# A change to a kernel

A Trainium2 kernel in raw Bass. Each change is traced through the code before it is run; then its result is given, and at the end why.

## The inputs

From the reference program:

~~~python
kernel_name = 'mk_gps_d1_gnn_r8_08c565'
~~~

The reference program's inputs, by name, type and shape:

~~~text
x: float32 [6250, 256]
src: int32 [100000]
dst: int32 [100000]
edge_attr_64: float32 [100000, 64]
node_vec1: float32 [6250, 1]
L0_gnn_W_self: float32 [256, 256]
L0_gnn_W_func: float32 [256, 256]
L0_gnn_W_att: float32 [1, 576]
L0_mix_Wq: float32 [256, 256]
L0_mix_bq: float32 [256]
L0_mix_Wk: float32 [256, 256]
L0_mix_bk: float32 [256]
L0_mix_Wv: float32 [256, 256]
L0_mix_bv: float32 [256]
L0_mix_Wo: float32 [256, 256]
L0_mix_bo: float32 [256]
L0_mix_W1: float32 [256, 1024]
L0_mix_b1: float32 [1024]
L0_mix_W2: float32 [1024, 256]
L0_mix_b2: float32 [256]
L0_mix_ln1_g: float32 [256]
L0_mix_ln1_b: float32 [256]
L0_mix_ln2_g: float32 [256]
L0_mix_ln2_b: float32 [256]
L0_ffn_router_w1: float32 [256, 128]
L0_ffn_router_b1: float32 [128]
L0_ffn_router_w2: float32 [128, 6]
L0_ffn_router_b2: float32 [6]
L0_ffn_expert_w1: float32 [6, 256, 256]
L0_ffn_expert_b1: float32 [6, 256]
L0_ffn_expert_w2: float32 [6, 256, 256]
L0_ffn_expert_b2: float32 [6, 256]
L0_ffn_expert_w3: float32 [6, 256, 256]
L0_ffn_expert_b3: float32 [6, 256]
~~~

## The kernel

This version passes the check below. Parts that the changes do not touch are left out, as marked.

~~~python
from contextlib import ExitStack
import concourse.bass as bass
from concourse import mybir
F32 = mybir.dt.float32
I32 = mybir.dt.int32
U32 = mybir.dt.uint32
BF16 = mybir.dt.bfloat16
F32R = mybir.dt.float32r
ALU = mybir.AluOpType
ACT = mybir.ActivationFunctionType
AX = mybir.AxisListType
N, D = 6250, 256
E, ED = 100000, 64
R = 125
GROUP = 2 * R
GROUPS = N // GROUP
BLOCKS = N // R
PAIRS = E // (2 * R)
STEPS = 450
QS, CS = 75, 6
JS = 2 * CS
LROW = CS * 2 * R
LPAD = -(-(LROW + 2) // 16) * 16
FF = 1024
# ... lines 25 to 32 stand in the diff
CHUNK = 32
SPLIT = 112
ATTRS = 3
AIN = [(GROUPS + ATTRS - 1 - k) // ATTRS for k in range(ATTRS)]
# ... lines 37 to 44 stand in the diff
BIG = 1e30
EPS = 1e-5
ROUND = 12582912.0
T = 256
PARTS = (10, 9, 6)
# ... lines 50 to 59 left out
    def did(self, ins):
        ins.then_inc(self.sem, 1)
        self.k += 1
    def settle(self):
        self.eng.wait_ge(self.sem, self.group * self.per + self.k)
    def end(self):
        assert self.k == self.per, (self.k, self.per)
def freed(eng, sem, count):
    if not (isinstance(count, int) and count <= 0):
        eng.wait_ge(sem, count)
# ... lines 70 to 74 left out
def build(nc, x, src, dst, attr, wselfT, wfuncT, wfunc, att_nodes, att_edge, wq, wk, wv, wo, w1, w2,
# ... lines 76 to 78 left out
    with ctx:
        def sb(name, shape, dt=F32, stack=ctx):
            return stack.enter_context(nc.sbuf_tensor(name, shape, dt))
        sems = {}
        def s(name):
            if name not in sems:
                sems[name] = ctx.enter_context(nc.semaphore(name))
            return sems[name]
        xn_rows = nc.dram_tensor("xn_rows", (N, D), F32).ap()
# ... lines 88 to 95 stand in the diff
        sorted_d = [nc.dram_tensor(f"sorted_d{p}", (n * (GROUPS - 1) * 128, D), F32).ap() for p, n in enumerate(FILLS)]
        y_d = [nc.dram_tensor(f"y_d{p}", (T * n, D), F32).ap() for p, n in enumerate(TILES)]
        def rows_of(t, g):
            v = t.rearrange("(g j p) d -> g p j d", j=2, p=R)
            return v[bass.ds(g, 1)].rearrange("g p j d -> (g p) j d")
        ident = sb("ident", [128, 128])
# ... lines 102 to 107 left out
        iota_h = sb("iota_h", [R, HIS])
        ones_row = sb("ones_row", [1, 128])
# ... lines 110 to 114 left out
        rb1_c = sb("rb1_c", [128, 1])
# ... lines 116 to 128 stand in the diff
        def early(k, n=LROW):
            return acc[0:QS, k * (LROW + 4):k * (LROW + 4) + n]
        src_i, dst_i, src_f, dst_f, rel_l = early(0).bitcast(I32), early(1).bitcast(I32), early(2), early(3), early(4)
# ... lines 132 to 138 stand in the diff
        ew_n = acc[:, after_s2:after_s2 + E // R]
        after_ew = after_s2 + E // R
        p_exp = acc[:, after_ew:after_ew + 2 * D].rearrange("p (j n) -> p j n", j=2)
        p_phi = [acc[:, after_ew + (1 + k) * 2 * D:after_ew + (2 + k) * 2 * D].rearrange("p (j n) -> p j n", j=2)
                 for k in range(2)]
        tabs = sb("tabs", [QS, 8, CS])
        tab_i = sb("tab_i", [QS, 2, CS], I32)
# ... lines 146 to 152 left out
        work = sb("work", [128, 16 * 512])
        def w(k, shape, n=1):
            v = work[0:shape[0], 512 * k:512 * (k + n)]
            size = 1
            for a in shape[1:]:
                size *= a
            v = v[:, 0:size]
            if len(shape) == 3:
                v = v.rearrange("p (a b) -> p a b", a=shape[1])
            return v
# ... lines 163 to 184 stand in the diff
        per = work[0:R, 512 * 14:512 * 16]
        rden, have = per[:, 0:BLOCKS], per[:, 50:100]
        mv_b = per[:, 100:200].rearrange("p (b k) -> p b k", k=2)
        lnv_b, rstd_b, std_b = per[:, 200:250], per[:, 250:300], per[:, 300:350]
# ... lines 189 to 201 left out
        st = sb("st", [R, 2, 6])
# ... lines 203 to 207 left out
        wexp = sb("wexp", [128, 2 * ZS * (D + 1)])
        assert 3 * EXPERTS * 2 * D <= 2 * ZS * (D + 1)
# ... lines 210 to 217 stand in the diff
        w1_s = sb("w1_s", [128, 2, FF], stack=place)
# ... lines 219 to 222 left out
        a_rel = sb("a_rel", [R, QS, JS], stack=place)
# ... lines 224 to 230 stand in the diff
        place.close()
        place = ExitStack()
# ... lines 233 to 235 left out
        c_self, c_xn, c_x2 = ([w(2 * a, [R, 2, D]), w(2 * a + 1, [R, 2, D])] + [g_all[0:R, 3 + 2 * a + k] for k in range(2)]
# ... lines 237 to 243 left out
        bank = [ctx.enter_context(nc.psum_tensor(f"bank{i}", [128, 512], F32)) for i in range(8)]
        def pt(b):
            return bank[b][:, 0:2 * GROUP].rearrange("p (c n) -> p c n", c=2)
        def pr_(b):
            return bank[b][0:R, :].rearrange("p (j n) -> p j n", j=2)
# ... lines 249 to 261 left out
        def last_blocks():
# ... lines 263 to 269 stand in the diff
                sp.dma_start(dst_, src_).then_inc(s(sem), 16)
            def load_rows(sem, dst_, src_):
                for a, b in ((0, SPLIT), (SPLIT, R)):
                    sp.dma_start(dst_[a:b], src_[a:b]).then_inc(s(sem), 16)
# ... lines 274 to 283 left out
            load("w_in", wfunc_s[:], cols(wfunc))
# ... lines 285 to 291 stand in the diff
            sp.wait_ge(s("small_out"), 16)
            load("blk_in", blk_row[:], blk_d[None, :])
            attr_v = attr.rearrange("(p c k) f -> c p k f", p=R, k=CHUNK)
            def attr_in(c):
                freed(sp, s("attr_used"), c - ATTRS + 1)
                load_rows(f"third_in{c % ATTRS}", attr_s[:, c % ATTRS], attr_v[c])
# ... lines 298 to 308 stand in the diff
                sp.wait_ge(s("normed"), g + 1)
                load_rows(f"rows_out{g % LN}", rows_of(xn_rows, g), n_x[g % LN])
                if g > 1:
# ... lines 312 to 319 stand in the diff
                    sp.wait_ge(s("lr_done"), 2)
# ... lines 321 to 341 stand in the diff
            load("w2_in", w2_s[:], cols(w2))
# ... lines 343 to 347 left out
            for k in range(6):
                load("w2_in", rv[:, k, :], rowvecs[k:k + 1, :].to_broadcast([R, D]))
# ... lines 350 to 356 stand in the diff
                sp.wait_ge(s(f"tiles_out{k}"), 16 * TOUT[k])
# ... lines 358 to 444 left out
        def _(pool):
# ... lines 446 to 459 left out
            pool.affine_select(out=bm, in_=bm, compare_op=ALU.is_ge, fill=0.0, base=HEAD - 1,
                               pattern=[[HEAD, 128 // HEAD], [0, HEAD]],
                               channel_multiplier=-1).then_inc(s("consts"), 1)
            pool.iota(iota_r[:], [[1, R]], base=0, channel_multiplier=0, **iota).then_inc(s("consts"), 1)
            pool.iota(iota_e[:], [[1, EXPERTS]], base=0, channel_multiplier=0, **iota).then_inc(s("consts"), 1)
            pool.memset(ones[:], 1.0).then_inc(s("consts"), 1)
            pool.memset(zeros, 0.0).then_inc(s("consts"), 1)
# ... lines 467 to 473 stand in the diff
                for d_, s_ in ((src_i, src), (dst_i, dst)):
                    pool.indirect_dma_start(d_[:, c * 2 * R:(c + 1) * 2 * R], None,
                                            s_.rearrange("(t e) -> t e", e=2 * R), at).then_inc(s("sd_in"), 16)
            pool.wait_ge(s("w_in"), 16 * LOADS_EARLY)
            def attr_times(c):
                h = c % ATTRS
                pool.wait_ge(s(f"third_in{h}"), 32 * (c // ATTRS + 1))
                pool.tensor_tensor(attr_s[:, h], attr_s[:, h], awe[:, None, :].to_broadcast([R, CHUNK, ED]),
# ... lines 482 to 493 stand in the diff
                pool.tensor_tensor(
                    away[:, p % HS, :].rearrange("p (j n) -> p j n", n=HIS),
                    iota_h[:, None, :].to_broadcast([R, JS, HIS]),
                    a_hi[:, p:p + 1, :].rearrange("p a j -> p j a").to_broadcast([R, JS, HIS]),
                    ALU.subtract).then_inc(s("away"), 1)
            for k in range(LN):
                pool.wait_ge(s(f"rows_out{k}"), 32 * GIN[k])
            for p in range(HS):
                away_of(p)
# ... lines 503 to 507 left out
                                        ).then_inc(s("ew_in"), 16)
# ... lines 509 to 516 stand in the diff
                z = n % ZS
# ... lines 518 to 524 stand in the diff
                step_rows(n)
            pool.wait_ge(s("soft_v"), 3)
            for k0, k1 in ((0, 2), (3, 5)):
                pool.memset(acc[:, k0 * (LROW + 4):k1 * (LROW + 4)], 0.0).then_inc(s("soft_in"), 1)
# ... lines 529 to 545 stand in the diff
                pool.wait_ge(s("normed"), GROUPS + 2 * (GROUP0[p] + PARTS[p]))
                for b in blocks_of_part(p):
                    for k in range(2):
                        pool.indirect_dma_start(sorted_d[p], bass.IndirectOffsetOnAxis(ap=rt_i[:, b, k:k + 1], axis=0),
                                                accv[:, b, 0:D], None).then_inc(s(f"sent{p}"), 16)
# ... lines 551 to 565 left out
        def _(pe):
            def mm(o, l, r, first, last_, **kw):
                return pe.matmul(o, l, r, start=first, stop=last_, **kw)
# ... lines 569 to 573 left out
            last.then_inc(s("tab_ps"), 1)
            pe.wait_ge(s("tab_v"), 1)
# ... lines 576 to 606 stand in the diff
                pe.wait_ge(s("p1_v"), 2 * g + j + 1)
                for c in range(2):
                    last = mm(bank[7][:, c * 129:(c + 1) * 129], p_phi[g % 2][:, j, c * 128:(c + 1) * 128],
                              p_v[g % 2][j][:, c, :], False, False, skip_group_check=True)
# ... lines 611 to 620 stand in the diff
            mm(bank[7][:, 0:258], zeros[:, 0:128], zeros[:, 0:258], True, False, skip_group_check=True)
            for i in range(GROUPS + 3):
# ... lines 623 to 649 stand in the diff
                    pe.wait_ge(s("lr_oh"), q + 1)
                    freed(pe, s("masked"), 4 * (q - HS + 1))
# ... lines 652 to 658 stand in the diff
                                  s2_p[:, bass.ds(q + j // 2 * QS, 1), :].rearrange("p a k -> p (a k)"), True, True)
# ... lines 660 to 774 left out
# ... lines 775 to 795 stand in the diff
# ... lines 796 to 812 left out
            def ranks(p):
                n = 2 * PARTS[p] * EXPERTS
                pe.wait_ge(s("r_dve"), 3 * p + 3)
                pe.wait_ge(s("have"), 2)
                mm(bank[6][0:R, 280:280 + n], tri[:], r_m[:, 0:n], True, False)
                mm(bank[6][0:R, 280:280 + n], ones[:], r_cum[:, 0:n], False, True)
# ... lines 819 to 828 stand in the diff
# ... lines 829 to 872 left out
            def layer3(k):
# ... lines 874 to 876 left out
                for j in range(2):
                    for c in range(2):
                        last = mm(ph(6 + k % 2)[:, j, :], g_h2[k % 2][:, c, j * 128:(j + 1) * 128],
# ... lines 880 to 887 stand in the diff
# ... lines 888 to 896 left out
        def _(act):
# ... lines 898 to 903 left out
            def n_rstd(g):
                m, l, r = (mv, lnv, rstd) if g % 2 == 0 else (mv2, lnv2, rstd2)
                act.wait_ge(s("var"), 2 * g + 2)
                act.activation(l[:], m[:, :, 1], ACT.Ln, bias=eps_c[:]).then_inc(s("ln"), 1)
                act.wait_ge(s("ln"), g + 1)
                act.activation(r[:], l[:], ACT.Exp, scale=-0.5).then_inc(s("rstd"), 1)
# ... lines 910 to 926 stand in the diff
                act.activation(p_v[g % 2][j][:, :, 0:128], kv[:, D:2 * D].rearrange("p (c n) -> p c n", c=2),
                               ACT.Copy).then_inc(s("p1_v"), 1)
                act.wait_ge(s("p1_exp"), 4 * g + 2 * j + 1)
                act.activation(kv[:, 0:D], kv[:, 0:D], ACT.Relu).then_inc(s("p1_exp"), 1)
            act.wait_ge(s("v_ones"), 4)
            for i in range(GROUPS + 3):
                if i < GROUPS:
                    n_rstd(i)
# ... lines 935 to 943 stand in the diff
# ... lines 944 to 993 left out
            act.activation(t_l, e_l, ACT.Exp).then_inc(s("p_exp"), 1)
            m_norm(0)
            m_turn(0)
# ... lines 997 to 1009 stand in the diff
            def norm_copy(g):
                act.wait_ge(s("c_T1"), g + 1)
                freed(act, s("c_rh_ps"), g - 1)
                act.activation(c_xT[g % 2], pt(1), ACT.Copy).then_inc(s("c_xT"), 1)
            def router_relu(g):
                act.wait_ge(s("c_rh_ps"), g + 1)
                freed(act, s("c_lg_ps"), g - 1)
                act.activation(c_rh[g % 2], bank[3 + 4 * (g % 2)][:, 0:GROUP], ACT.Relu,
                               bias=rb1_c[:]).then_inc(s("c_rh"), 1)
            def route_exp(p):
                n = 2 * PARTS[p]
                act.wait_ge(s("r_dve"), 3 * p + 1)
                act.activation(r_pr[:, 0:n * EXPERTS], r_pr[:, 0:n * EXPERTS], ACT.Exp).then_inc(s("r_act"), 1)
# ... lines 1023 to 1030 stand in the diff
                    norm_copy(i - 2)
# ... lines 1032 to 1078 left out
        def _(v):
# ... lines 1080 to 1114 left out
            v.tensor_tensor(tab_t[:, 1, :], tab_t[:, 1, :], iota_t[:], ALU.add).then_inc(s("tab_v"), 1)
# ... lines 1116 to 1127 left out
            t.did(v.tensor_scalar(tabs[:, 4, :], tabs[:, 2, :], float(R), None, ALU.mult))
# ... lines 1129 to 1135 stand in the diff
                                ALU.add).then_inc(s("attr_used"), 1)
            def kv_phi(g):
# ... lines 1138 to 1145 stand in the diff
                t.did(v.tensor_copy(dst_f, dst_i))
                t.settle()
                for c in range(CS):
                    e_ = slice(c * 2 * R, (c + 1) * 2 * R)
                    ins = v.tensor_scalar(rel_l[:, e_], dst_f[:, e_], tabs[:, 4, c:c + 1], None, ALU.subtract)
# ... lines 1151 to 1157 left out
                v.tensor_scalar(hi_l, hi_l, ROUND, -ROUND, ALU.add, ALU.add).then_inc(s("l_done"), 1)
                v.wait_ge(s("l_done"), 3)
                v.scalar_tensor_tensor(lr_l[:, 0, :], hi_l, -float(LO), src_f, ALU.mult, ALU.add).then_inc(s("lr_done"), 1)
                v.tensor_copy(lr_l[:, 1, :], rel_l).then_inc(s("lr_done"), 1)
            def index_columns(a):
                v.wait_ge(s("a_ps"), a + 1)
# ... lines 1164 to 1170 stand in the diff
                t.did(v.tensor_tensor(reset[:, 1:LROW], dst_f[:, 1:LROW], dst_f[:, 0:LROW - 1], ALU.not_equal))
# ... lines 1172 to 1181 left out
            for g in range(GROUPS + 3):
                if g + 1 < GROUPS:
# ... lines 1184 to 1194 stand in the diff
# ... lines 1195 to 1198 left out
            def parts(whole, part, sem):
                for k in range(PART):
                    v.tensor_copy(part(k), whole(0)).then_inc(s(sem), 1)
                    if k < PART - 1:
                        v.wait_ge(s(sem), k + 1)
                        t.did(v.tensor_copy(whole(1), part(k)))
# ... lines 1205 to 1218 stand in the diff
                v.wait_ge(s("away"), n + 1)
# ... lines 1220 to 1232 left out
            def selected(n):
                h = n % HS
                v.wait_ge(s("sel_sums"), n + 1)
                v.wait_ge(s("masked"), 4 * n + 4)
# ... lines 1237 to 1243 stand in the diff
                t.did(v.memset(lr_oh[h][:, 2 * LROW:], 0.0))
            t.settle()
            one_hots(0)
            one_hots(1)
            for n in range(QS):
                if n + 2 < QS:
                    one_hots(n + 2)
                select(n)
# ... lines 1252 to 1456 left out
            v.tensor_scalar(have, den, 0.0, None, ALU.is_gt).then_inc(s("have"), 1)
            v.tensor_scalar(tri[:], iota_r[:], iota_p[0:R], None, ALU.is_gt).then_inc(s("have"), 1)
# ... lines 1459 to 1462 left out
            def residual(g):
                k = g % CBUF
                v.wait_ge(s(f"group_in{k}"), 32 * GIN[k] + 96 * (g // CBUF + 1))
                for j in range(2):
                    ins = v.scalar_tensor_tensor(c_self[k][:, j], c_self[k][:, j], have[:, 2 * g + j:2 * g + j + 1],
                                                 c_xn[k][:, j], ALU.mult, ALU.add)
# ... lines 1469 to 1481 stand in the diff
                v.wait_ge(s(f"group_in{g % CBUF}"), 32 * GIN[g % CBUF] + 96 * (g // CBUF + 1))
                v.scalar_tensor_tensor(c_x1[k], c_x1[k], 0.0, c_x2[g % CBUF], ALU.max, ALU.add).then_inc(s("c_x1"), 1)
                v.wait_ge(s("c_x1"), g + 1)
                for j in range(2):
# ... lines 1486 to 1499 stand in the diff
                                    ALU.mult).then_inc(s("normed"), 1)
# ... lines 1501 to 1505 left out
            def route(p):
# ... lines 1507 to 1584 left out
# ... lines 1585 to 1591 stand in the diff
# ... lines 1592 to 1659 left out
        bkv=c(np.concatenate([a["L0_mix_bk"], a["L0_mix_bv"]])[None]),
# ... lines 1661 to 1677 left out
~~~

## The check

Each version is built for the chip and then run in the instruction-level simulator with its race detector on. The run must end, and the outputs must be finite and agree with the reference within bounds. A version can fail by a data race, a semaphore race, a deadlock, NaN or inf, wrong values, a read of memory that it has not written, or a refusal by the build. The simulator fills memory that was never written with NaN and refuses most reads of bytes that still belong to an earlier tile.

## Change 1, to the kernel above

~~~diff
--- before.py
+++ after.py
@@ -25,8 +25,8 @@
 FC = FF // 128
 HEAD = 32
 EXPERTS = 6
-LO = 128
-HIS = -(-N // LO)
+LO = R
+HIS = BLOCKS
 PART = 3
 ZS = STEPS // GROUPS
 HS = ZS // CS
@@ -37,8 +37,12 @@
 ON_ACT = 10
 LN = 6
 CBUF = 4
-KV_BANKS = (0, 1, 5, 6)
-INDEX_BANKS = [2 + (a + 1) % 2 for a in range(6)]
+ROTATION = (0, 1, 3, 4, 5, 6)
+PRODUCTS = [("blocks", 0, 0)] + [(kind, g, j) for i in range(1, GROUPS + 1) for kind, g, j in
+            [("func", i - 1, 0), ("func", i - 1, 1), ("kv", i - 1, 0), ("kv", i - 1, 1)]
+            + ([("index", i - 8, 0)] if 8 <= i < 14 else [])] + [("spread", k, 0) for k in range(PART)]
+SLOT = {p: n for n, p in enumerate(PRODUCTS)}
+READ_BY = {"func": "scored", "kv": "p1_phi", "index": "a_done", "blocks": "spread"}
 GIN = [(GROUPS + LN - 1 - k) // LN for k in range(LN)]
 XB = 4
 TOUT = [(GROUPS + XB - 1 - k) // XB for k in range(XB)]
@@ -88,8 +92,7 @@
         xnT_d = nc.dram_tensor("xnT_d", (GROUPS, 128, 2 * GROUP), F32).ap()
         self_rows = nc.dram_tensor("self_rows", (N, D), F32).ap()
         mix_rows = nc.dram_tensor("mix_rows", (N, D), F32).ap()
-        s1_d = nc.dram_tensor("s1_d", (N, 1), F32).ap()
-        s2_d = nc.dram_tensor("s2_d", (1, N), F32).ap()
+        func_rows = nc.dram_tensor("func_rows", (N, D), F32).ap()
         ew_d = nc.dram_tensor("ew_d", (PAIRS, 2 * R), F32).ap()
         blk_d = nc.dram_tensor("blk_d", (STEPS,), I32).ap()
         lr_d = nc.dram_tensor("lr_d", (QS, 2 * LROW), BF16).ap()
@@ -116,13 +119,12 @@
         eb_c = sb("eb_c", [128, 2, EXPERTS, 2])
         wself_s = sb("wself_s", [128, 2, D])
         wfunc_s = sb("wfunc_s", [128, 2, D])
-        wfuncT_s = sb("wfuncT_s", [128, 2, D])
+        wfuncT_s = sb("wfuncT_s", [128, 2, D + 2])
         rw1_s = sb("rw1_s", [128, 2, 128])
         rw2_s = sb("rw2_s", [128, EXPERTS])
         attn_c = sb("attn_c", [128, 2, 2])
-        u_s = sb("u_s", [128, 2, 2])
         a_s = sb("a_s", [R, HS, 2, JS])
-        s1_rows = sb("s1_rows", [HIS, LO])
+        sc = sb("sc", [R, 2, BLOCKS])
         blk_row = sb("blk_row", [1, STEPS], I32)
         acc = sb("acc", [R, BLOCKS * (D + 1)])
         accv = acc[:].rearrange("p (b n) -> p b n", n=D + 1)
@@ -132,7 +134,9 @@
         hi_l = early(0)
         lr_l = early(5, LROW).bitcast(BF16)
         lr_l = lr_l.rearrange("p (a e) -> p a e", a=2)
-        s2_rows = early(6, CS * R)
+        spread = acc[0:BLOCKS, 6 * (LROW + 4):6 * (LROW + 4) + CS * QS // 2].bitcast(BF16)
+        s2_c = acc[0:BLOCKS, 6 * (LROW + 4) + 228:6 * (LROW + 4) + 228 + 2 * R].rearrange("p (k n) -> p k n", k=2)
+        s2_b = acc[0:BLOCKS, 6 * (LROW + 4) + 480:6 * (LROW + 4) + 480 + 192].bitcast(BF16).rearrange("p (k n) -> p k n", k=PART)
         ew_l, reset, e_l, b_l = early(0), early(1, LROW + 1), early(2), early(4)
         valid, t_l, f_l = early(5), early(6), early(7)
         after_s2 = 6 * (LROW + 4) + CS * R
@@ -163,22 +167,22 @@
         xn_in, xnT_in = w(0, [R, 2, D]), w(1, [128, 2, GROUP])
         f_self = w(1, [R, 2, D])
         n_x = [w(4 + k, [R, 2, D]) for k in range(LN)]
-        n_xT, p_s = [w(k, [128, 2, GROUP]) for k in (2, 3, 0, 1)], [w(10 + k, [2, GROUP]) for k in range(2)]
+        n_xT, f_s = [w(k, [128, 2, GROUP]) for k in (2, 3, 0, 1)], [w(10 + k, [R, 2, D]) for k in range(2)]
         wkv_s, zeros = w(12, [128, 2, 2 * D], 2), w(15, [128, 260])
         eps_c = sb("eps_c", [R, 1])
-        bk_r, bv_bc = sb("bk_r", [1, D]), sb("bv_bc", [128, D])
+        bk_r, bv_bc = sb("bk_r", [PART, 2, D]), sb("bv_bc", [128, D])
+        bk_p, ones_p = sb("bk_p", [PART, PART + 1, D], BF16), sb("ones_p", [PART, 128], BF16)
         p_v = [[spare[0:R, (2 * k + j) * 258:(2 * k + j + 1) * 258].rearrange("p (c n) -> p c n", c=2) for j in range(2)]
                for k in range(2)]
         l_self = sb("l_self", [R, 2, D])[:]
         tab_t = w(0, [1, 2, PAIRS], 2)
         away, sel = w(6, [R, HS, JS * HIS], 4), w(10, [R, HS, JS * HIS], 4)
-        s2_t = w(2, [R, 2, CS * QS], 2)
-        s1_t = w(14, [128, 2, HIS])
+        s1_t = w(14, [R, HIS])
+        blocks_oh = w(14, [QS, CS, BLOCKS])
         m_q, m_e, m_r, m_n = w(2, [128, 2, GROUP]), w(3, [128, 2, GROUP]), w(4, [128, 2, GROUP]), w(5, [128, 2, GROUP])
         m_z, m_y, m_yb, m_yT = w(6, [R, 2, D]), w(7, [R, 2, D]), w(8, [R, 2, D]), w(9, [128, 2, GROUP])
         m_h = w(10, [128, FC, GROUP], 4)
         m_z2, m_o = w(14, [R, 2, D]), w(15, [R, 2, D])
-        c_aT = [w(6, [128, 2, GROUP]), w(7, [128, 2, GROUP])]
         c_x1, c_xT = [w(8, [R, 2, D]), w(9, [R, 2, D])], [w(10, [128, 2, GROUP]), w(11, [128, 2, GROUP])]
         c_rh = [w(12, [128, 2 * GROUP])[:, k * GROUP:(k + 1) * GROUP] for k in range(2)]
         NB = 2 * max(PARTS)
@@ -210,8 +214,10 @@
         wexpv = wexp[:, 0:3 * EXPERTS * 2 * D].rearrange("p (l e c n) -> p l e c n", l=3, e=EXPERTS, c=2)
         attr_s = wexp[0:R, 0:ATTRS * CHUNK * ED].rearrange("p (h k f) -> p h k f", h=ATTRS, f=ED)
         ring = wexp[0:R, :].rearrange("p (t n) -> p t n", n=D + 1)
-        lr_bc = [wexp[:, k * LPAD:k * LPAD + LROW].bitcast(BF16) for k in range(HS)]
-        lr_oh = [wexp[:, (HS + k) * LPAD:(HS + k) * LPAD + LROW + 2].bitcast(BF16) for k in range(HS)]
+        LR0 = 2 * ZS * (D + 1) - HS * LPAD
+        assert LR0 + LPAD >= ATTRS * CHUNK * ED and LR0 >= HS * LPAD
+        lr_bc = [wexp[:, LR0 + (k + 1) % HS * LPAD:LR0 + (k + 1) % HS * LPAD + LROW].bitcast(BF16) for k in range(HS)]
+        lr_oh = [wexp[:, k * LPAD:k * LPAD + LROW + 2].bitcast(BF16) for k in range(HS)]
         place = ExitStack()
         wq_s = sb("wq_s", [128, 2, D], stack=place)
         wo_s = sb("wo_s", [128, 2, D], stack=place)
@@ -224,7 +230,7 @@
         a_hi = sb("a_hi", [R, QS, JS], stack=place)
         a_u = sb("a_u", [R, QS, JS], stack=place)
         a_p = a_hi
-        s1_p = sb("s1_p", [128, PART, HIS], BF16, stack=place)
+        s1_p = sb("s1_p", [R, PART, HIS], BF16, stack=place)
         s2_p = sb("s2_p", [R, CS * QS, PART], BF16, stack=place)
         onehot = sb("onehot", [R, 2 * CS, R], stack=place)
         junk = onehot[:].rearrange("p a b -> p (a b)")
@@ -263,7 +269,7 @@
             return blocks_of_part(len(PARTS) - 1)
         assert all(2 * (TILES[p] - 2) >= 2 * PARTS[p - 1] for p in range(1, len(PARTS)))
         block = ctx.enter_context(nc.Block())
-        LOADS_EARLY, LOADS_MIX, LOADS_LATE, CONSTS = 6, 21, 3 * EXPERTS, 13
+        LOADS_EARLY, LOADS_MIX, LOADS_LATE, CONSTS = 7, 20, 3 * EXPERTS, 13
         @block.sync
         def _(sp):
             def load(sem, dst_, src_):
@@ -285,7 +291,8 @@
             load("w_in", attn_c[:], att_nodes)
             load("w_in", wkv_s[:, :, 0:D], cols(wk))
             load("w_in", wkv_s[:, :, D:2 * D], cols(wv))
-            load("w_in", bk_r[:], bkv[:, 0:D])
+            load("w_in", wfuncT_s[:, :, 0:D], cols(wfuncT))
+            load("w_in", bk_r[:, 0, :], bkv[:, 0:D].to_broadcast([PART, D]))
             load("w_in", awe[:], att_edge.to_broadcast([R, ED]))
             sp.wait_ge(s("tab_v"), 2)
             load("small_out", blk_d.rearrange("(q c) -> q c", c=CS), tab_i[:, 1, :])
@@ -298,11 +305,12 @@
             def columns_out(g):
                 sp.wait_ge(s("columns"), g + 1)
                 load(f"tiles_out{g % XB}", xnT_d[g], n_xT[g % XB].rearrange("p c n -> p (c n)"))
-            def scores_out(g):
-                sp.wait_ge(s("n_s"), g + 1)
-                n = slice(g * GROUP, (g + 1) * GROUP)
-                load(f"n_s_out{g % 2}", s1_d[n, :].rearrange("n a -> a n"), p_s[g % 2][0:1, :])
-                load(f"n_s_out{g % 2}", s2_d[:, n], p_s[g % 2][1:2, :])
+            def func_out(g):
+                sp.wait_ge(s("f_done"), 2 * g + 2)
+                load_rows(f"f_out{g % 2}", rows_of(func_rows, g), f_s[g % 2])
+            def third_in(q):
+                freed(sp, s("lr_oh"), q - HS + 1)
+                load(f"third_in{(q + 1) % HS}", lr_bc[q % HS], lr_d[q:q + 1].to_broadcast([128, 2 * LROW]))
             for c in range(ATTRS - 1):
                 attr_in(c)
             for g in range(GROUPS):
@@ -312,8 +320,8 @@
                     columns_out(g - 2)
                     if g - 2 + LN < GROUPS:
                         x_in(g - 2 + LN)
-                if g > 2:
-                    scores_out(g - 3)
+                if g > 3:
+                    func_out(g - 4)
                 if g + ATTRS - 1 < GROUPS:
                     attr_in(g + ATTRS - 1)
                 if g == 12:
@@ -321,21 +329,15 @@
                     load("small_out", lr_d, lr_l.rearrange("p a e -> p (a e)"))
             columns_out(GROUPS - 2)
             columns_out(GROUPS - 1)
-            for g in range(GROUPS - 3, GROUPS):
-                scores_out(g)
-            for k in range(2):
-                sp.wait_ge(s(f"n_s_out{k}"), 32 * ((GROUPS + 1 - k) // 2))
-            sp.wait_ge(s("consts"), CONSTS)
-            load("s1_in", s1_rows[0:HIS - 1, :], s1_d[0:(HIS - 1) * LO, :].rearrange("(h l) a -> h (l a)", l=LO))
-            load("s1_in", s1_rows[HIS - 1:HIS, 0:N - (HIS - 1) * LO], s1_d[(HIS - 1) * LO:N, :].rearrange("n a -> a n"))
             sp.wait_ge(s("small_out"), 32)
+            for q in range(HS - 1):
+                sp.wait_ge(s("attr_used"), GROUPS - HS + q + 1)
+                third_in(q)
+            for g in range(GROUPS - 4, GROUPS):
+                func_out(g)
             sp.wait_ge(s("attr_used"), GROUPS)
             load("small_out", ew_d.rearrange("t e -> (t e)").rearrange("(p k) -> p k", p=R), ew_n)
-            def third_in(q):
-                freed(sp, s("lr_oh"), q - HS + 1)
-                load(f"third_in{q % HS}", lr_bc[q % HS], lr_d[q:q + 1].to_broadcast([128, 2 * LROW]))
-            for q in range(HS):
-                third_in(q)
+            third_in(HS - 1)
             load("w2_in", wq_s[:], cols(wq))
             load("w2_in", wo_s[:], cols(wo))
             load("w2_in", w1_s[:], cols(w1))
@@ -350,7 +352,6 @@
             load("w2_in", eb_c[:, 0], eb1)
             load("w2_in", eb_c[:, 1], eb2)
             load("w2_in", wself_s[:], cols(wselfT))
-            load("w2_in", wfuncT_s[:], cols(wfuncT))
             load("w2_in", rw1_s[:], cols(rw1))
             load("w2_in", rw2_s[:], rw2)
             for k in range(XB):
@@ -467,7 +468,7 @@
             pool.memset(eps_c[:], EPS).then_inc(s("consts"), 1)
             pool.iota(iota_p[:], [[0, 1]], base=0, channel_multiplier=1, **iota).then_inc(s("consts"), 1)
             pool.iota(iota_h[:], [[1, HIS]], base=0, channel_multiplier=0, **iota).then_inc(s("consts"), 1)
-            pool.memset(s1_rows[:], 0.0).then_inc(s("consts"), 1)
+            pool.memset(ones_p[:], 1.0).then_inc(s("consts"), 1)
             pool.wait_ge(s("tab_v"), 2)
             for c in range(CS):
                 at = bass.IndirectOffsetOnAxis(ap=tab_i[:, 0, c:c + 1], axis=0)
@@ -482,12 +483,6 @@
                                    ALU.mult).then_inc(s("attr_mul"), 1)
             for c in range(GROUPS):
                 attr_times(c)
-            for k in range(2):
-                pool.wait_ge(s(f"n_s_out{k}"), 32 * ((GROUPS + 1 - k) // 2))
-            for c in range(CS):
-                pool.indirect_dma_start(s2_rows[:, c * R:(c + 1) * R], None, s2_d.rearrange("a (b n) -> (a b) n", n=R),
-                                        bass.IndirectOffsetOnAxis(ap=tab_i[:, 1, c:c + 1], axis=0)
-                                        ).then_inc(s("s2_in"), 16)
             pool.wait_ge(s("a_done"), 6)
             def away_of(p):
                 freed(pool, s("masked"), 4 * (p - HS + 1))
@@ -509,8 +504,8 @@
             for p in range(HS, QS):
                 away_of(p)
             pool.wait_ge(s("lr_used"), QS)
-            for k in range(LN):
-                pool.wait_ge(s(f"rows_out{k}"), 32 * ((GROUPS + LN - 1 - k) // LN))
+            for k in range(2):
+                pool.wait_ge(s(f"f_out{k}"), 32 * ((GROUPS + 1 - k) // 2))
             pool.memset(ring[:, :, D:D + 1], 1.0).then_inc(s("ring_ones"), 1)
             pool.wait_ge(s("ring_ones"), 1)
             def step_rows(n):
@@ -518,7 +513,7 @@
                 freed(pool, s("stepped"), n - ZS + 1)
                 for k in range(2):
                     j = 2 * (n % CS) + k
-                    pool.indirect_dma_start(ring[:, 2 * z + k, 0:D], None, xn_rows,
+                    pool.indirect_dma_start(ring[:, 2 * z + k, 0:D], None, func_rows,
                                             bass.IndirectOffsetOnAxis(ap=a_src[:, n // CS, j:j + 1], axis=0)
                                             ).then_inc(s(f"rows_in{z // 3}"), 16)
             for n in range(ZS - 2):
@@ -529,17 +524,6 @@
             pool.memset(acc[:, 7 * (LROW + 4):], 0.0).then_inc(s("soft_in"), 1)
             for n in range(ZS - 2, STEPS):
                 step_rows(n)
-            def residual(g):
-                k = g % CBUF
-                pool.wait_ge(s("have"), 1)
-                pool.wait_ge(s(f"group_in{k}"), 32 * GIN[k] + 96 * (g // CBUF + 1))
-                for j in range(2):
-                    pool.tensor_scalar(c_self[k][:, j], c_self[k][:, j], have[:, 2 * g + j:2 * g + j + 1], None,
-                                       ALU.mult).then_inc(s("c_pool"), 1)
-                pool.wait_ge(s("c_pool"), 2 * g + 2)
-                pool.tensor_tensor(c_self[k], c_self[k], c_xn[k], ALU.add).then_inc(s("c_res"), 1)
-            for g in range(PARTS[0]):
-                residual(g)
             def send(p):
                 pool.wait_ge(s("filled"), 16 * len(PARTS) * (GROUPS - 1))
                 pool.wait_ge(s("slots"), p + 1)
@@ -576,31 +560,37 @@
             mm(bank[1][0:QS, 0:PAIRS], ones_row[:, 0:QS], tab_t[:, 1, :], True, True).then_inc(s("tab_ps"), 1)
             pe.wait_ge(s("tab_v"), 2)
             pe.wait_ge(s("consts"), 4)
-            pe.wait_ge(s("tab_v"), 3)
+            pe.wait_ge(s("tab_v"), 4)
             pe.wait_ge(s("consts"), CONSTS)
+            def its_bank(kind, g, j):
+                return bank[ROTATION[SLOT[kind, g, j] % len(ROTATION)]]
+            def bank_read(kind, g, j):
+                n = SLOT[kind, g, j] - len(ROTATION)
+                if n >= 0:
+                    was, g0, j0 = PRODUCTS[n]
+                    pe.wait_ge(s(READ_BY[was]), g0 + 1 if was in ("index", "blocks") else 2 * g0 + j0 + 1)
             def transposes(g):
                 pe.wait_ge(s("normed"), g + 1)
-                freed(pe, s("columns"), g - 1)
-                if 9 <= g < 15:
-                    pe.wait_ge(s("a_done"), g - 8)
+                freed(pe, s("columns"), g)
                 for c in range(2):
                     for j in range(2):
-                        last = pe.transpose(pt(2 + g % 2)[:, c, j * R:(j + 1) * R], n_x[g % LN][:, j, c * 128:(c + 1) * 128],
+                        last = pe.transpose(pt(2)[:, c, j * R:(j + 1) * R], n_x[g % LN][:, j, c * 128:(c + 1) * 128],
                                             ident[0:R, 0:R])
                 last.then_inc(s("turned"), 1)
-            def scores(g):
+            def func(g, j):
                 pe.wait_ge(s("columns"), g + 1)
-                freed(pe, s("n_s"), g)
+                bank_read("func", g, j)
                 for c in range(2):
-                    last = mm(bank[4][0:2, 0:GROUP], u_s[:, c, :], n_xT[g % XB][:, c, :], c == 0, c == 1)
-                last.then_inc(s("n_s_ps"), 1)
+                    last = mm(its_bank("func", g, j)[0:R, 0:D + 2], n_xT[g % XB][:, c, j * R:(j + 1) * R], wfuncT_s[:, c, :],
+                              c == 0, c == 1)
+                last.then_inc(s("func"), 1)
             def kv_part(g, j):
-                freed(pe, s("p1_phi"), 2 * (g - 2) + j + 1)
-                to = bank[KV_BANKS[2 * (g % 2) + j]]
+                bank_read("kv", g, j)
+                to = its_bank("kv", g, j)
                 for c in range(2):
                     mm(to[0:R, :], n_xT[g % XB][:, c, j * R:(j + 1) * R], wkv_s[:, c, :], c == 0, False,
                        skip_group_check=True)
-                last = mm(to[0:R, 0:D], ones_row[:, 0:R], bk_r[:], False, True, skip_group_check=True)
+                last = mm(to[0:R, 0:D], ones_p[:, 0:R], bk_p[:, PART, :], False, True, skip_group_check=True)
                 last.then_inc(s("p1_kv"), 1)
             def kv_sum(g, j):
                 pe.wait_ge(s("p1_phi"), 2 * g + j + 1)
@@ -611,10 +601,10 @@
                 last.then_inc(s("p1_sum"), 1)
             def index_columns(a):
                 pe.wait_ge(s("l_done"), a // 2 + 1)
-                freed(pe, s("a_done"), a)
+                bank_read("index", a, 0)
                 for j in range(CS):
                     k = CS * (a % 2) + j
-                    last = pe.transpose(bank[INDEX_BANKS[a]][0:R, j * QS:(j + 1) * QS], (src_f, rel_l, hi_l)[a // 2][:, k * R:(k + 1) * R],
+                    last = pe.transpose(its_bank("index", a, 0)[0:R, j * QS:(j + 1) * QS], (src_f, rel_l, hi_l)[a // 2][:, k * R:(k + 1) * R],
                                         ident[0:QS, 0:QS])
                 last.then_inc(s("a_ps"), 1)
             pe.wait_ge(s("v_ones"), 4)
@@ -623,27 +613,34 @@
                 if i < GROUPS:
                     transposes(i)
                 if 0 <= i - 1 < GROUPS:
-                    scores(i - 1)
+                    func(i - 1, 0)
+                    func(i - 1, 1)
                     kv_part(i - 1, 0)
                     kv_part(i - 1, 1)
                 if 8 <= i < 14:
                     index_columns(i - 8)
+                if i == GROUPS + 2:
+                    pe.wait_ge(s("scored"), 2 * GROUPS)
+                    pe.transpose(bank[2][0:BLOCKS, 0:R], sc[:, 1, :], ident[0:R, 0:R]).then_inc(s("look_ps"), 1)
                 if i >= 3:
                     kv_sum(i - 3, 0)
                     kv_sum(i - 3, 1)
+                if i == 0:
+                    pe.wait_ge(s("tab_v"), 5)
+                    for c in range(CS):
+                        last = pe.transpose(its_bank("blocks", 0, 0)[0:BLOCKS, c * QS:(c + 1) * QS], blocks_oh[:, c, :], ident[0:QS, 0:QS])
+                    last.then_inc(s("tab_ps"), 1)
             mm(bank[7][:, 0:258], zeros[:, 0:128], zeros[:, 0:258], False, True,
                skip_group_check=True).then_inc(s("kv_done"), 1)
-            pe.wait_ge(s("n_s"), GROUPS)
-            pe.wait_ge(s("a_done"), 6)
-            pe.wait_ge(s("s1_in"), 32)
-            pe.transpose(bank[6][:, 0:HIS], s1_rows[:], ident[0:HIS, 0:HIS]).then_inc(s("look_ps"), 1)
-            pe.wait_ge(s("s2_in"), 16 * CS)
-            for c in range(CS):
-                last = pe.transpose(bank[0][0:R, c * QS:(c + 1) * QS], s2_rows[:, c * R:(c + 1) * R], ident[0:QS, 0:QS])
+            pe.wait_ge(s("spread"), 1)
+            pe.wait_ge(s("s2_parts"), PART)
+            for k in range(PART):
+                bank_read("spread", k, 0)
+                last = mm(its_bank("spread", k, 0)[0:R, 0:CS * QS], s2_b[:, k, 0:R], spread, True, True)
             last.then_inc(s("look_ps"), 1)
             pe.wait_ge(s("a_done"), 6)
             pe.wait_ge(s("s1_parts"), PART)
-            pe.wait_ge(s("s2_parts"), PART)
+            pe.wait_ge(s("s2_spread"), PART)
             def body(i):
                 for h in range(HS):
                     q = i * HS + h
@@ -652,7 +649,7 @@
                     for j in range(JS):
                         for p in range(PART):
                             mm(bank[1 + 2 * h + j // CS][:, (j % CS) * HIS:(j % CS + 1) * HIS],
-                               lr_oh[h][:, j * R:j * R + 128], s1_p[:, p, :], p == 0, p == PART - 1)
+                               lr_oh[h][0:R, j * R:j * R + 128], s1_p[:, p, :], p == 0, p == PART - 1)
                     for j in range(JS):
                         last = mm(bank[2 + 2 * h][:, CS * HIS + PART * j:CS * HIS + PART * (j + 1)],
                                   lr_oh[h][0:R, LROW + j * R:LROW + j * R + 128],
@@ -775,21 +772,6 @@
             pe.wait_ge(s("soft_v"), 5)
             repeated(pe, GROUPS - 1, body)
             body(GROUPS - 1, False)
-            def agg_turn(g):
-                pe.wait_ge(s("columns"), GROUPS + max(0, g - 1))
-                for c in range(2):
-                    for j in range(2):
-                        last = pe.transpose(pt(5 * (g % 2))[:, c, j * R:(j + 1) * R],
-                                            accv[:, 2 * g + j, c * 128:(c + 1) * 128], ident[0:R, 0:R])
-                last.then_inc(s("turned"), 1)
-            def gnn(g):
-                pe.wait_ge(s("columns"), GROUPS + g + 1)
-                freed(pe, s("c_r"), 2 * (g - 1))
-                for j in range(2):
-                    for c in range(2):
-                        last = mm(pr_(2 + 2 * (g % 2))[:, j, :], c_aT[g % 2][:, c, j * R:(j + 1) * R], wfuncT_s[:, c, :],
-                                  c == 0, c == 1)
-                last.then_inc(s("c_gnn"), 1)
             def norm_turn(g):
                 pe.wait_ge(s("normed"), GROUPS + 2 * (g + 1))
                 freed(pe, s("c_xT"), g)
@@ -819,10 +801,6 @@
                 mm(bank[6][0:R, 272:272 + EXPERTS], ones[:], r_e[:, 0, :], True, True).then_inc(s("r_ps"), 1)
             pe.wait_ge(s("summed"), STEPS)
             for i in range(GROUPS + 4):
-                if i < GROUPS:
-                    agg_turn(i)
-                if 0 <= i - 1 < GROUPS:
-                    gnn(i - 1)
                 if 0 <= i - 2 < GROUPS:
                     norm_turn(i - 2)
                 if 0 <= i - 3 < GROUPS:
@@ -880,8 +858,6 @@
                                   wexpv[:, 2, e, c, :].rearrange("p e n -> p (e n)"), c == 0, c == 1)
                 last.then_inc(s("g_o"), 1)
             pe.wait_ge(s("wexp_in"), 16 * LOADS_LATE)
-            pe.wait_ge(s("columns"), 2 * GROUPS)
-            pe.wait_ge(s("c_r"), 2 * GROUPS)
             pe.wait_ge(s("c_xT"), GROUPS)
             pe.wait_ge(s("c_lg"), GROUPS)
             for i in range(-3, ALL_TILES):
@@ -910,17 +886,18 @@
             act.wait_ge(s("consts"), CONSTS)
             def n_columns(g):
                 act.wait_ge(s("turned"), g + 1)
-                freed(act, s("n_s_ps"), g - XB + 1)
                 freed(act, s("p1_kv"), 2 * (g - XB + 1))
                 freed(act, s(f"tiles_out{g % XB}"), 16 * (g // XB))
-                act.activation(n_xT[g % XB], pt(2 + g % 2), ACT.Copy).then_inc(s("columns"), 1)
-            def n_scores(g):
-                act.wait_ge(s("n_s_ps"), g + 1)
-                freed(act, s(f"n_s_out{g % 2}"), 32 * (g // 2))
-                act.activation(p_s[g % 2], bank[4][0:2, 0:GROUP], ACT.Copy).then_inc(s("n_s"), 1)
+                act.activation(n_xT[g % XB], pt(2), ACT.Copy).then_inc(s("columns"), 1)
+            def func_copy(g, j):
+                act.wait_ge(s("func"), 2 * g + j + 1)
+                if j == 0:
+                    freed(act, s(f"f_out{g % 2}"), 32 * (g // 2))
+                act.activation(f_s[g % 2][:, j], bank[ROTATION[SLOT["func", g, j] % len(ROTATION)]][0:R, 0:D],
+                               ACT.Copy).then_inc(s("f_done"), 1)
             def kv_parts(g, j):
                 act.wait_ge(s("p1_kv"), 2 * g + j + 1)
-                kv = bank[KV_BANKS[2 * (g % 2) + j]][0:R, :]
+                kv = bank[ROTATION[SLOT["kv", g, j] % len(ROTATION)]][0:R, :]
                 freed(act, s("p1_phi"), 2 * (g - 1) + j + 1)
                 act.activation(p_exp[:, j], kv[:, 0:D], ACT.Exp).then_inc(s("p1_exp"), 1)
                 freed(act, s("p1_sum"), 2 * (g - 2) + j + 1)
@@ -935,9 +912,17 @@
                 if 0 <= i - 2 < GROUPS:
                     n_columns(i - 2)
                 if i >= 3:
-                    n_scores(i - 3)
+                    for j in range(2):
+                        func_copy(i - 3, j)
                     for j in range(2):
                         kv_parts(i - 3, j)
+                if i == 1:
+                    act.wait_ge(s("tab_ps"), 3)
+                    act.activation(spread, bank[ROTATION[0]][0:BLOCKS, 0:CS * QS], ACT.Copy).then_inc(s("spread"), 1)
+            act.wait_ge(s("look_ps"), 2)
+            for k in range(PART):
+                act.activation(s2_p[:, :, k], bank[ROTATION[SLOT["spread", k, 0] % len(ROTATION)]][0:R, 0:CS * QS],
+                               ACT.Copy).then_inc(s("s2_spread"), 1)
             def sel_sums(i):
                 for h in range(HS):
                     n = i * HS + h
@@ -997,13 +982,9 @@
             repeated(act, GROUPS - 1, body)
             body(GROUPS - 1, False)
             m_norm2(GROUPS - 1)
-            def agg_copy(g):
-                act.wait_ge(s("turned"), GROUPS + g + 1)
-                freed(act, s("c_gnn"), g - 1)
-                act.activation(c_aT[g % 2], pt(5 * (g % 2)), ACT.Copy).then_inc(s("columns"), 1)
             def row_rstd(g):
-                act.wait_ge(s("var"), 3 * GROUPS + g + 1)
-                act.activation(lnv_b[:, 2 * g:2 * g + 2], mv_b[:, 2 * g:2 * g + 2, 1], ACT.Ln).then_inc(s("ln"), 1)
+                act.wait_ge(s("var"), 3 * GROUPS + 2 * g + 2)
+                act.activation(lnv_b[:, 2 * g:2 * g + 2], mv_b[:, 2 * g:2 * g + 2, 1], ACT.Ln, bias=eps_c[:]).then_inc(s("ln"), 1)
                 act.wait_ge(s("ln"), 2 * GROUPS + g + 1)
                 act.activation(rstd_b[:, 2 * g:2 * g + 2], lnv_b[:, 2 * g:2 * g + 2], ACT.Exp,
                                scale=-0.5).then_inc(s("rstd"), 1)
@@ -1023,8 +1004,6 @@
                 act.wait_ge(s("r_dve"), 3 * p + 2)
                 act.activation(rx[:, 4, 0:n], rx[:, 3, 0:n], ACT.Exp).then_inc(s("r_act"), 1)
             for i in range(GROUPS + 4):
-                if i < GROUPS:
-                    agg_copy(i)
                 if 0 <= i - 1 < GROUPS:
                     row_rstd(i - 1)
                 if 0 <= i - 2 < GROUPS:
@@ -1129,7 +1108,29 @@
             t.settle()
             v.tensor_copy(tab_i[:, 1, :], tabs[:, 3, :]).then_inc(s("tab_v"), 1)
             v.wait_ge(s("tab_ps"), 1)
-            v.tensor_copy(u_s[:].rearrange("p c k -> p (c k)"), bank[0][:, 0:4]).then_inc(s("tab_v"), 1)
+            v.wait_ge(s("w_in"), 16 * LOADS_EARLY)
+            v.tensor_copy(wfuncT_s[:, :, D:D + 2], bank[0][:, 0:4].rearrange("p (c k) -> p c k", c=2)).then_inc(s("tab_v"), 1)
+            v.wait_ge(s("consts"), CONSTS)
+            for k in range(PART):
+                t.did(v.tensor_copy(bk_p[:, k, :], bk_r[:, 0, :]))
+                t.settle()
+                if k < PART - 1:
+                    t.did(v.tensor_copy(bk_r[:, 1, :], bk_p[:, k, :]))
+                    t.settle()
+                    t.did(v.tensor_tensor(bk_r[:, 0, :], bk_r[:, 0, :], bk_r[:, 1, :], ALU.subtract))
+                    t.settle()
+            t.did(v.tensor_scalar(bk_p[:, PART, :], bk_p[:, 0, :], ident[0:PART, 0:1], None, ALU.mult))
+            t.settle()
+            t.did(v.scalar_tensor_tensor(bk_p[:, PART, :], bk_p[:, 1, :], ident[0:PART, 1:2], bk_p[:, PART, :], ALU.mult, ALU.add))
+            t.settle()
+            v.scalar_tensor_tensor(bk_p[:, PART, :], bk_p[:, 2, :], ident[0:PART, 2:3], bk_p[:, PART, :], ALU.mult,
+                                   ALU.add).then_inc(s("tab_v"), 1)
+            for c in range(CS):
+                ins = v.tensor_scalar(blocks_oh[:, c, :], iota_h[0:QS, :], tabs[:, 3, c:c + 1], None, ALU.is_equal)
+                if c < CS - 1:
+                    t.did(ins)
+            t.settle()
+            ins.then_inc(s("tab_v"), 1)
             def p1_edges(c):
                 v.wait_ge(s("attr_mul"), c + 1)
                 v.tensor_reduce(ew_n[:, c * CHUNK:(c + 1) * CHUNK], attr_s[:, c % ATTRS], AX.X,
@@ -1138,8 +1139,13 @@
                 for j in range(2):
                     v.wait_ge(s("p1_exp"), 4 * g + 2 * j + 2)
                     freed(v, s("p1_sum"), 2 * (g - 2) + j + 1)
-                    v.scalar_tensor_tensor(p_phi[g % 2][:, j], p_exp[:, j], 1.0, bank[KV_BANKS[2 * (g % 2) + j]][0:R, 0:D], ALU.min,
+                    v.scalar_tensor_tensor(p_phi[g % 2][:, j], p_exp[:, j], 1.0, bank[ROTATION[SLOT["kv", g, j] % len(ROTATION)]][0:R, 0:D], ALU.min,
                                            ALU.add).then_inc(s("p1_phi"), 1)
+            def keep_scores(g):
+                for j in range(2):
+                    v.wait_ge(s("f_done"), 2 * g + j + 1)
+                    v.tensor_copy(sc[:, :, 2 * g + j], bank[ROTATION[SLOT["func", g, j] % len(ROTATION)]][0:R, D:D + 2]
+                                  ).then_inc(s("scored"), 1)
             def index_rows():
                 v.wait_ge(s("sd_in"), 16 * 2 * CS)
                 v.tensor_copy(src_f, src_i).then_inc(s("l_done"), 1)
@@ -1164,7 +1170,7 @@
                 to = (a_src, a_rel, a_hi)[a // 2]
                 j0 = CS * (a % 2)
                 v.tensor_copy(to[:, :, j0:j0 + CS].rearrange("p q j -> p j q"),
-                              bank[INDEX_BANKS[a]][0:R, 0:CS * QS].rearrange("p (j q) -> p j q", q=QS)).then_inc(s("a_done"), 1)
+                              bank[ROTATION[SLOT["index", a, 0] % len(ROTATION)]][0:R, 0:CS * QS].rearrange("p (j q) -> p j q", q=QS)).then_inc(s("a_done"), 1)
             def segment_starts():
                 t.did(v.memset(reset[:, 0:1], 0.0))
                 t.did(v.memset(reset[:, LROW:LROW + 1], 0.0))
@@ -1184,11 +1190,12 @@
                     p1_statistics(g + 1)
                 if g < GROUPS:
                     p1_norm(g)
-                if 9 <= g < 15:
-                    index_columns(g - 9)
+                if 10 <= g < 16:
+                    index_columns(g - 10)
                 if 0 <= g - 1 < GROUPS:
                     p1_edges(g - 1)
                 if g >= 3:
+                    keep_scores(g - 3)
                     kv_phi(g - 3)
                 if g == 6:
                     index_rows()
@@ -1205,14 +1212,12 @@
                         t.settle()
                         t.did(v.tensor_tensor(whole(0), whole(0), whole(1), ALU.subtract))
                         t.settle()
+            v.wait_ge(s("scored"), 2 * GROUPS)
             v.wait_ge(s("look_ps"), 1)
-            t.did(v.tensor_copy(s1_t[:, 0, :], bank[6][:, 0:HIS]))
+            t.did(v.tensor_copy(s2_c[:, 0, :], bank[2][0:BLOCKS, 0:R]))
             t.settle()
-            parts(lambda k: s1_t[:, k, :], lambda k: s1_p[:, k, :], "s1_parts")
-            v.wait_ge(s("look_ps"), 2)
-            t.did(v.tensor_copy(s2_t[:, 0, :], bank[0][0:R, 0:CS * QS]))
-            t.settle()
-            parts(lambda k: s2_t[:, k, :], lambda k: s2_p[:, :, k], "s2_parts")
+            parts(lambda k: s2_c[:, k, :], lambda k: s2_b[:, k, 0:R], "s2_parts")
+            parts(lambda k: sc[:, 0, :] if k == 0 else s1_t, lambda k: s1_p[:, k, :], "s1_parts")
             def select(n):
                 h = n % HS
                 v.wait_ge(s("lr_used"), n + 1)
@@ -1237,7 +1242,7 @@
                 v.tensor_tensor(a_u[:, n, :], a_s[:, h, 0, :], a_s[:, h, 1, :], ALU.add).then_inc(s("selected"), 1)
             def one_hots(n):
                 h = n % HS
-                v.wait_ge(s(f"third_in{h}"), 16 * (2 * AIN[h] + n // HS + 1))
+                v.wait_ge(s(f"third_in{(n + 1) % HS}"), 16 * (2 * AIN[(n + 1) % HS] + n // HS + 1))
                 freed(v, s("lr_used"), n - HS + 1)
                 v.tensor_scalar(lr_oh[h][:, 0:2 * LROW], lr_bc[h], iota_p[:], None, ALU.is_equal).then_inc(s("lr_oh"), 1)
             for h in range(HS):
@@ -1469,13 +1474,9 @@
                 o.did(ins)
             def rows(g):
                 k = g % 2
-                v.wait_ge(s("c_gnn"), g + 1)
-                if g < PARTS[0]:
-                    v.wait_ge(s("c_res"), g + 1)
-                if g == 0 or g >= PARTS[0]:
-                    o.settle()
-                for j in range(2):
-                    v.scalar_tensor_tensor(c_x1[k][:, j], pr_(2 + 2 * k)[:, j], rden[:, 2 * g + j:2 * g + j + 1],
+                o.settle()
+                for j in range(2):
+                    v.scalar_tensor_tensor(c_x1[k][:, j], accv[:, 2 * g + j, 0:D], rden[:, 2 * g + j:2 * g + j + 1],
                                            c_self[g % CBUF][:, j], ALU.mult, ALU.add).then_inc(s("c_r"), 1)
                 v.wait_ge(s("c_r"), 2 * g + 2)
                 v.sem_inc(s("c_t"), 1)
@@ -1486,14 +1487,10 @@
                     o.did(v.bn_stats(st[:, j, :], c_x1[k][:, j, :]))
                 o.settle()
                 for j in range(2):
-                    o.did(v.bn_aggr(mv_b[:, 2 * g + j, :], st[:, j, :]))
-                o.settle()
-                v.tensor_scalar(mv_b[:, 2 * g:2 * g + 2, 1], mv_b[:, 2 * g:2 * g + 2, 1], EPS, None,
-                                ALU.add).then_inc(s("var"), 1)
+                    v.bn_aggr(mv_b[:, 2 * g + j, :], st[:, j, :]).then_inc(s("var"), 1)
             def norm(g):
                 k = g % 2
                 v.wait_ge(s("rstd"), 2 * GROUPS + g + 1)
-                v.wait_ge(s("turned"), GROUPS + g + 1)
                 for j in range(2):
                     b = 2 * g + j
                     v.tensor_scalar(accv[:, b, 0:D], c_x1[k][:, j], mv_b[:, b, 0:1], rstd_b[:, b:b + 1], ALU.subtract,
@@ -1585,7 +1582,7 @@
                 o.settle()
                 v.sem_inc(s("slots"), 1)
             for i in range(GROUPS + 4):
-                if PARTS[0] <= i < GROUPS:
+                if i < GROUPS:
                     residual(i)
                 if 0 <= i - 2 < GROUPS:
                     norm(i - 2)
~~~

### Trace

**Step 1, hunks in order.**
- `LO=R=125`, `HIS=50`. `ROTATION`/`PRODUCTS` replace `KV_BANKS` and `INDEX_BANKS`.
- DRAM: `s1_d` and `s2_d` go, `func_rows` comes.
- SBUF: `wfuncT_s` is 258 wide. `u_s` and `s1_rows` go, `sc` comes. `spread`, `s2_c`, `s2_b` sit in the `acc` slot of early(6).
- Work area: `f_s` in w10/w11; `bk_r`, `bk_p`, `ones_p` are tensors; `s1_t`, `blocks_oh` in w14; `c_aT` goes.
- `lr_bc`/`lr_oh` are re-placed in `wexp`; `s1_p` has R rows.
- SP: 7 early loads, 20 mix loads, `func_out`, earlier `third_in` on shifted semaphores.
- Pool: `ones_p` memset, no s2 gather, waits on `f_out`, gathers `func_rows`, no residual.
- PE: rotation banks, `func`, bf16 bias, `blocks`/`spread`, score transpose in bank 2, no `agg_turn`/`gnn`.
- ACT: `func_copy`, `spread`, `s2_spread`; no `agg_copy`; eps as Ln bias.
- DVE: bias parts, `blocks_oh`, `keep_scores`, residual for all groups, `rows` from `accv`, two `var` increments per group.

**Step 2, algebra and layout.** Is the function matrix still applied once? The ring now gathers `func_rows`, and `rows` takes `accv * rden + c_self`; the removed `gnn` product was linear, so it commutes with the sum. `sc[:, :, 2 * g + j]` puts node (2g+j)*125+p at row p, column 2g+j, which is lo, hi for `LO=125`. The printed `-float(LO)` follows the constant. The transpose `blocks_oh[75,50]` → bank 0 `[0:50, c*75:...]`, then K=50, M=125, N=450, gives column c*75+q, which is how body reads `s2_p` (`q + j//2*QS`). Columns agree.

**Step 3, sizes.** `away`/`sel`: 3*600=1800 floats in 2048. `spread` 0..225, `s2_c` 228..478, `s2_b` 480..672, all below the 750 where `ew_n` begins. Body bank: 300+36 columns. `wexp` has 9252 floats; LR0=4740. `lr_oh` ends before 4512. `lr_bc[2]` is 4740..6240, `lr_bc[0]` 6244..7744, `lr_bc[1]` 7748..9248. New SBUF is about 3 KiB less what went; the total cannot be formed from the printed lines.

**Step 4, shared semaphores and `attr_s`.** `attr_s` covers 0..6144, so of the `lr_bc` buffers only `lr_bc[2]` meets it. `third_in(0)` uses `third_in1`, whose last chunk is 22; SP waits `attr_used` 23. `third_in(1)` uses `third_in2`, chunk 23, wait 24. `third_in(2)` comes after `attr_used` 25. `one_hots(0)` waits 16*(2*8+1) on `third_in1`: sixteen chunk DMAs plus one. For n=3 the count is one higher, and SP waits `lr_oh` 1 first. The counts hold. `lr_oh` writes follow all DVE edge reads.

**Step 5, bank rotation.** Slot 0 is `blocks`, bank 0; slot 6 is `func(1,1)`, which waits `spread` 1. ACT gives this at i=1 from `tab_ps` 3, posted by PE at i=0. Middle, before index products: `func(g,0)` waits `kv(g-2,0)`; `kv(g,0)` waits `func(g-1,0)` by `scored`. At PE trip i that needs DVE trip i+1, `keep_scores(i-2)`; it wants ACT trip i+1, whose `n_columns(i-1)` and `func_copy(i-2)` need PE trip i-1 only. No cycle. At i=9, `kv(8,1)` slot 37 waits slot 31 `kv(7,0)`, DVE trip 10, fed by PE trip 8. At i=10, slot 39 waits slot 33, index 0, `a_done` 1, done at DVE trip 10 from PE trip 8. At i=15, slot 64 waits index 5, DVE trip 15. Last: spread slots 107,108,109 take banks 6,0,1 and wait slots 101,102 (`p1_phi`) and 103 (`scored`). All kinds waited on exist in `READ_BY`.

**Step 6, two readers of one bank.** The PSUM page makes an ACT/DVE overlap in one bank and quadrant an error. `keep_scores` waits `f_done` of the same half before reading, and `kv_phi` waits the Relu's `p1_exp`. Bank 2: `transposes(g)` waits `columns` g; the score transpose comes after `columns` 25, and DVE's read precedes `s2_parts`, which body awaits. Bank 0's u copy precedes `tab_v` 3, while blocks waits 5.

**Step 7, start-up.** DVE waits `w_in` 112: seven loads are counted, all issued before SP waits `tab_v` 2, already given. Pool's 13 constants precede its own `tab_v` wait, and `ones_p` replaces `s1_rows` in the count. `ident` columns 0..2 put part k on partition k; K=3 with ones adds them into the kv group. Operand dtypes match within the matmul. `ins.then_inc(s("tab_v"), 1)` rides on the last one-hot, after a settle emitted later in the queue; earlier one-hots sit before it in DVE's strict FIFO.

**Step 8, `f_s` under `sel`.** `sel` covers w10..w13 and `f_s` is w10/w11. Who waits for `func_out(23)` and `func_out(24)` before `select(0)` writes? Pool's `f_out` waits come after `lr_used` 75, too late. SP, however, issues `func_out` 21..24 before `third_in(HS - 1)`, and DVE runs `one_hots(2)`, with its wait on that load, before `select(0)`. The Trainium skill's DMA page says a later descriptor's completion on the same queue and engine shows the earlier one has finished reading; the 128-partition load uses all 16 engines. The write therefore follows the reads, though only through this chain. Whether the detector credits it is a residual risk.

**Step 9, gather and the DRAM side.** `f_out0` total 32*13, `f_out1` 32*12, two DMAs per group: matches 25 groups. `func_copy` reuses a slot after 32*(g//2). Pool already waited all `rows_out` before `away_of`.

**Step 10, the tail.** `rows` reads `accv` on the engine that then overwrites it in `norm`, with `c_r` waited between. `residual` is settled before `rows`. `residual(0)` now reads `have` soon after its write; lines 1459 to 1462 are left out, so its own wait cannot be seen. `var`: 50+25, then two per group; ACT waits 75+2g+2. eps moved to the Ln bias `eps_c`, still allocated. Removed waits on `c_gnn`, `c_res` have no remaining printed user. PE's bank 1 write waits `normed`, which depends on ACT being past the mix phase.

**Step 11, weighing.** No certain fault stands. The riskiest new access is `sel` over `f_s`, closed by `third_in(HS - 1)` behind `func_out(24)` plus the wait in `one_hots(2)`; next is the early read of `have`. The forecast is a pass, with a data race as the main alternative.

Verdict before the run: it passes the check (chance of passing: 72 in 100).

### Result

The version failed with a data race.

~~~text
RaceCondition: Single-core race (core 0)
WRITE(work) without proper synchronization with prior op READ(work) which is PE instruction #423, but this WRITE is only synchronized with PE instructions through #422.
Prior Instruction I-6102 :  PE Matmult wait:S[columns]>=22 out=[dt.float32@bank2_set:[[512, 128], [1, 125]]] in=[dt.float32@ident_set:[[128, 125], [1, 125]], dt.float32@work_set+4096:[[8192, 125], [1, 128]]] start_tensor_calc=True stop_tensor_calc=True is_transpose=True tile_size=(128, 128) tile_position=(0, 0) 
Current Instruction I-1448 :  PL TensorTensor out=[dt.float32@work_set+3672:[[8192, 125], [1, 600]]] in=[dt.float32@iota_h_set:[[50, 125], [0, 12], [1, 50]], dt.float32@a_hi_set+12:[[900, 125], [1, 12], [0, 50]]] op=AluOpType.subtract  update:S[away]++1
~~~

## Trying a fix

The Pool write at `work_set+3672` is `away[:, 1]`: 3072 + 600, floats 3672 to 4271. The earlier PE read at 4096 is `n_x[4]`, slot 8; its `columns` 22 marks `transposes(22)`, and 22 % 6 = 4. Pool's `rows_out` waits cover only the DMA reads of `n_x`, and `a_done` 6 needs PE only through trip 13. Deleting Pool's `n_s_out` waits removed the chain score, `columns`, `turned`. Pool needs all 25 transposes finished; `turned` at GROUPS is posted by exactly those reads. Two possible gaps are mended: `sel` covers `f_s`, protected only through `third_in(2)`, so DVE gets the `f_out` waits. `residual(0)` moved to DVE without Pool's `have` wait; whether a left-out line replaces it cannot be seen.

~~~diff
--- before.py
+++ after.py
@@ -494,4 +494,5 @@
             for k in range(LN):
                 pool.wait_ge(s(f"rows_out{k}"), 32 * GIN[k])
+            pool.wait_ge(s("turned"), GROUPS)
             for p in range(HS):
                 away_of(p)
@@ -1251,4 +1252,6 @@
             one_hots(0)
             one_hots(1)
+            for k in range(2):
+                v.wait_ge(s(f"f_out{k}"), 32 * ((GROUPS + 1 - k) // 2))
             for n in range(QS):
                 if n + 2 < QS:
@@ -1468,4 +1471,5 @@
             def residual(g):
                 k = g % CBUF
+                v.wait_ge(s("have"), 2)
                 v.wait_ge(s(f"group_in{k}"), 32 * GIN[k] + 96 * (g // CBUF + 1))
                 for j in range(2):
~~~

`turned` reaches 25 with `transposes(24)`, which needs nothing from `away`, so the Pool wait closes the read without a cycle. The `f_out` totals are 416 and 384, and SP issues those stores before `third_in(2)`, so DVE cannot block itself. `have` reaches 2 before `residual(0)`. No memory is added. The tail's reuse of `c_x1` and the group buffers rests partly on left-out lines and could hide another race. Chance of passing: 74 in 100.

The patched version passed the check.

The run confirms that the three hunks together pass; it proves none of them alone, and the patched version was not run on a chip. The `turned` wait cures the reported fault. Its count is one group more than `away` needs: `transposes(24)` reads `n_x[0]` in w4, which `away` does not cover, so 24 would do, and the sentence above that Pool needs all 25 is too strong. Nor do the `rows_out` waits cover only the DMA reads. The last stores wait for `normed`, and through DVE's `kv_phi(20)` and its `p1_sum` wait that orders Pool after PE's trip 21, which agrees with the message's #422. Only `transposes(22)` and `transposes(23)` were left open under `away`. The `have` hunk rests on a guess at left-out lines 1459 to 1462, and its count of 2 also waits for `tri`, which `residual` does not read; Pool's deleted wait was for 1. The `f_out` waits add order before `select`. The rest of the change is kept.

## Why change 1 failed

The deciding rule is the overview page's: engines run unsynchronised unless a semaphore orders them. Before the change Pool waited for the score stores, which followed the scores and so every transpose; that block went with the s2 gather. The increment rides on each group's last transpose, and the TensorE page says that matmuls complete in program order. A chip could be harmed, with PE transposing subtraction results in place of normalised rows (not run).

The trace in hindsight. Step 9 passed over the fault: "Pool already waited all `rows_out` before `away_of`". It took the stores as the only readers of `n_x`. Step 1 noted "no s2 gather", but no step asked what the `n_s_out` waits deleted with it had ordered for the next Pool writes. Listing the last readers of w6 to w9, groups 20 to 23 on PE, would have shown it.

Step 8 raised `sel` over `f_s` and closed it with a later load's completion. That argument holds on one ring, where a later packet's write comes after an earlier packet's read, and the load spans all 16 engines. Nothing orders packets across engines, so it depends on the queue and on that spread. No run shows whether the checker objects here. The patched version leaves nothing to that chain: DVE waits for both `f_out` totals before the first `select`.

Step 10 left the early read of `have` open. The patched version adds a wait there.

To carry over. When a change deletes a block together with its waits, list every engine that last reads the bytes the next instructions on that queue overwrite, and find for each a remaining wait, or a chain of waits, that orders it. A store's completion semaphore covers the store's read; by itself it does not cover another engine's read of the same tile.
